# A change to a kernel

A Trainium2 kernel in raw Bass. Each change is traced through the code before it is run; then its result is given, and at the end why.

## The inputs

From the reference program:

~~~python
kernel_name = 'mk_perceiver_d1_seqx_r8_d2a0ea'
~~~

The reference program's inputs, by name, type and shape:

~~~text
x: float32 [128, 32, 128]
ctx_768: float32 [128, 257, 96]
L0_xattn_Wq: float32 [128, 1024]
L0_xattn_Wk: float32 [96, 1024]
L0_xattn_Wv: float32 [96, 1024]
L0_xattn_Wo: float32 [1024, 128]
L0_xattn_bo: float32 [128]
L0_attn_mix_k: float32 [1, 1, 128]
L0_attn_mix_v: float32 [1, 1, 128]
L0_attn_mix_r: float32 [1, 1, 128]
L0_attn_W_key: float32 [128, 128]
L0_attn_W_value: float32 [128, 128]
L0_attn_W_receptance: float32 [128, 128]
L0_attn_W_output: float32 [128, 128]
L0_attn_time_decay: float32 [16]
L0_attn_time_first: float32 [16]
L0_ffn_Wr: float32 [8, 128]
L0_ffn_br: float32 [8]
L0_ffn_W1: float32 [8, 512, 128]
L0_ffn_b1: float32 [8, 512]
L0_ffn_W2: float32 [8, 128, 512]
L0_ffn_b2: float32 [8, 128]
~~~

## The kernel

This version passes the check below. Parts that the changes do not touch are left out, as marked.

~~~python
from contextlib import ExitStack
import concourse.bass as bass
from concourse import mybir
ALU = mybir.AluOpType
ACT = mybir.ActivationFunctionType
AX = mybir.AxisListType
F32 = mybir.dt.float32
F16 = mybir.dt.float16
I32 = mybir.dt.int32
U32 = mybir.dt.uint32
P = 128
EPS = 1e-5
FMAX = 3.4028234663852886e38
def wait(eng, sem, value):
    if isinstance(value, int) and value <= 0:
        return
    eng.wait_ge(sem, value)
class Chain:
    def __init__(self, eng, sem):
        self.eng, self.sem, self.base, self.count = eng, sem, 0, 0
    def at(self, base):
        self.base, self.count = base, 0
    def link(self, ins):
        self.count += 1
        ins.then_inc(self.sem, 1)
        self.eng.wait_ge(self.sem, self.base + self.count)
    def mark(self, ins):
        self.count += 1
        ins.then_inc(self.sem, 1)
def perceiver_layer_kernel(nc, x, ctx, ctxT, WqT, WkT, WvT, Wo, bo, mixT, W4T, WrT, br, W1T, b1T_d, W2T, b2, out):
    B, N, C = x.shape
    _, M, CC = ctx.shape
    HD = WqT.shape[0]
    H = 16
    D = HD // H
    SCALE = float(D) ** -0.5
    TOK = B * N
    G = TOK // P
    GB = P // N
    QT = H * N // P
    Q = H * N
    MC = M // P
    LAST = M - 1
    assert M == MC * P + 1 and Q == 512
    NP2 = 2
    CH = 8
    CT = G // CH
    SEQ = CT * GB
    T = CT * P
    E = WrT.shape[1]
    FF = W1T.shape[2]
    FC = FF // P
    HS = C // H
    R3 = 3
    MG = 2
    MS = MG * GB
    MT = MG * P
    MCH = G // MG
    LR = R3 * QT
    RW = C + 3
    NT = G + E
    UN = 4
    PK = 8
    NK = NT // PK
    FAR = 1 << 20
    top = ExitStack()
    def sb(name, shape, dt=F32):
        return top.enter_context(nc.sbuf_tensor(name, shape, dt))
    def sem(name):
        return top.enter_context(nc.semaphore(name))
    with top:
        bank = [top.enter_context(nc.psum_tensor(f"bank{i}", [P, 512], F32)) for i in range(8)]
        R = sb("R", [P, G, RW])
        X = R[:, :, 0:C]
        identf = sb("identf", [P, P])
# ... lines 76 to 92 left out
        NQ = 4
        GQ = G // NQ
# ... lines 95 to 161 left out
        s_cTh = sem("s_cTh")
        s_z = [sem(f"s_z{i}") for i in range(NP2)]
        s_cT = sem("s_cT")
        s_q = sem("s_q")
        s_qh = sem("s_qh")
        s_ql = sem("s_ql")
        s_S = sem("s_S")
        s_nmax = sem("s_nmax")
        s_exp = sem("s_exp")
        s_rs = sem("s_rs")
        s_pn = sem("s_pn")
        s_ehi = sem("s_ehi")
        s_elo = sem("s_elo")
        s_left = sem("s_left")
        s_L12 = sem("s_L12")
        s_T = sem("s_T")
        s_Th = sem("s_Th")
        s_Tl = sem("s_Tl")
        s_PV = sem("s_PV")
        s_Oh = sem("s_Oh")
        s_Ol = sem("s_Ol")
        s_y = sem("s_y")
        s_res = sem("s_res")
        s_w2 = sem("s_w2")
        s_tab = sem("s_tab")
        s_texp = sem("s_texp")
        s_tdve = sem("s_tdve")
        s_m = {n: sem("m_" + n) for n in ("w", "zero", "stat", "mv", "rs", "rs2", "xd", "xn", "xT", "xc", "k", "v", "r", "ek", "er", "er1", "sum",
                                          "esum", "dx", "mdx", "xm", "ekv", "fab", "cs", "st", "scl", "sst", "dn", "num", "dm",
                                          "rec", "o", "y", "res", "stat3")}
        s_w3 = sem("s_w3")
        s_w3r = [sem(f"s_w3r{h}") for h in range(4)]
        s_w3h = sem("s_w3h")
# ... lines 195 to 207 left out
        s_store = [sem(f"s_store{u}") for u in range(4)]
        s_t = {n: sem("t_" + n) for n in ("xn", "xT", "xh", "xl", "h", "hr", "hh", "hl", "y", "yb", "out")}
        block = top.enter_context(nc.Block())
        arena = ExitStack()
        def asb(name, shape, dt=F32):
            return arena.enter_context(nc.sbuf_tensor(name, shape, dt))
        x1h = asb("x1h", [P, TOK], F16)
        x1l = asb("x1l", [P, TOK], F16)
        bob = asb("bob", [P, C])
        Ahi = asb("Ahi", [P, H, CC], F16)
        Alo = asb("Alo", [P, H, CC], F16)
        Bhi = asb("Bhi", [CC, H, C], F16)
        Blo = asb("Blo", [CC, H, C], F16)
        raw = asb("raw", [P, NP2, GB, MC, CC])
        NC8 = NP2 * GB
        chi = asb("chi", [P, NC8, MC, CC], F16)
        clo = asb("clo", [P, NC8, MC, CC], F16)
        c256 = asb("c256", [P, CC])
        c256h = asb("c256h", [P, CC], F16)
        c256l = asb("c256l", [P, CC], F16)
        rawT = asb("rawT", [CC, NP2, GB, M])
        Z = asb("Z", [P, NP2, GB, QT, CC], F16)
        MP = M + 1
        cT = asb("cT", [CC, 4, 2, MP], F16)
        qh = asb("qh", [CC, NP2, GB, Q], F16)
        ql = asb("ql", [CC, NP2, GB, Q], F16)
        nmax = asb("nmax", [P, NP2, QT])
        sums = asb("sums", [P, NP2, QT])
        rsum = asb("rsum", [P, NP2, QT])
        Pe = asb("Pe", [P, NP2, QT, M])
        Pn = asb("Pn", [P, NP2, QT, M])
        e12p = asb("e12p", [P, NP2, P], F16)
        Th = asb("Th", [P, NP2, MC, Q], F16)
        Tl = asb("Tl", [P, NP2, MC, Q], F16)
        L12 = asb("L12", [P, NP2, P], F16)
        Oh = asb("Oh", [CC, NP2, H, P], F16)
        Ol = asb("Ol", [CC, NP2, H, P], F16)
        warena = ExitStack()
        wqT = warena.enter_context(nc.sbuf_tensor("wqT", [P, H // 2, P], F32))
        wkT = warena.enter_context(nc.sbuf_tensor("wkT", [P, H // 2, CC], F32))
        wvT = warena.enter_context(nc.sbuf_tensor("wvT", [P, H // 2, CC], F32))
        wo_r = warena.enter_context(nc.sbuf_tensor("wo_r", [P, H // 2, C], F32))
        warena.close()
        arena.close()
        late = ExitStack()
        def lsb(name, shape, dt=F32):
            return late.enter_context(nc.sbuf_tensor(name, shape, dt))
        w1r = lsb("w1r", [P, E, FF])
        w2fr = lsb("w2fr", [P, E, FF])
# ... lines 257 to 279 left out
        before = lsb("before", [P, G, E])
# ... lines 281 to 297 left out
        hh = lsb("hh", [P, UN, FC, P], F16)
        hl = lsb("hl", [P, UN, FC, P], F16)
        yb = lsb("yb", [P, UN, C + 1])
        yout = lsb("yout", [P, UN, C])
# ... lines 302 to 304 left out
        zdram = nc.dram_tensor("last_rows", [R3, B, CC], F16, kind="Internal").ap()
        SB = (0, 1, 2, 0)
        xt_dram = x.rearrange("(g b) n c -> (b n) g c", b=GB)
        out_rows = out.rearrange("b n c -> (b n) c")
        sorted_rows = nc.dram_tensor("sorted_rows", [NT * P, RW], F32, kind="Internal").ap()
        ctx_main = ctx[:, 0:MC * P, :].rearrange("b (p s) c -> p b s c", s=MC)
        def heads(buf, k):
            return buf[:, :, :].rearrange("p (q two) c -> p two q c", two=2)[:, k % 2, 4 * (k // 2):4 * (k // 2) + 4, :]
        def where(it, j):
            return 8 * it + j, 2 * it + j // GB, j % GB, (j // GB) % NP2
        def pe_scores(n, par, b, s4, tiles):
            wait(nc.tensor, s_cTh, n + 1)
            wait(nc.tensor, s_cT, n + 1)
            for t in tiles:
                wait(nc.tensor, s_exp, QT * n + 1 if t == 3 else QT * (n - 1) + (t or 3) + 1)
                for k, (w, c) in enumerate(((qh, 0), (qh, 1), (ql, 0))):
                    last = nc.tensor.matmul(bank[SB[t]][:, 0:M], w[:, par, b, t * P:(t + 1) * P],
                                            cT[:, s4, c, 0:M], start=(k == 0), stop=(k == 2))
                last.then_inc(s_S, 1)
        QB = (0, 1, 2, 3)
        def pe_q(k, c, tok, b=3, free=None):
            wait(nc.tensor, s_ql, k if free is None else free)
            for hh in range(QT):
                h = QT * c + hh
                for k, (w, a) in enumerate(((Ahi, x1h), (Ahi, x1l), (Alo, x1h))):
                    last = nc.tensor.matmul(bank[b][0:CC, hh * P:(hh + 1) * P], w[:, h, :], a[:, tok],
                                            start=(k == 0), stop=(k == 2))
            last.then_inc(s_q, 1)
        def pe_pv(n, par, s8, gp, b, pairs):
            wait(nc.tensor, s_Ol, n)
            k = 0
            for w, p, s in ((chi, Th, s_Th), (clo, Th, None), (chi, Tl, s_Tl)):
                for c in range(MC):
                    if s is not None:
                        wait(nc.tensor, s, MC * n + c + 1)
                    nc.tensor.matmul(bank[6][0:CC, :], w[:, s8, c, :], p[:, par, c, :], start=(k == 0), stop=False)
                    k += 1
            wait(nc.tensor, s_L12, n + 1)
            if b == 0:
                wait(nc.tensor, s_z[gp], 16 * QT * pairs)
            for t in range(QT):
                last = nc.tensor.matmul(bank[6][0:CC, t * P:(t + 1) * P], Z[:, gp, b, t, :], L12[:, par, :],
                                        start=False, stop=(t == QT - 1))
            last.then_inc(s_PV, 1)
        def pe_y(n, part, par):
            wait(nc.tensor, s_res, n - 5)
            if n_static(n) == 5:
                wait(nc.tensor, s_abl, 8)
            for h in range(part * QT, part * QT + QT):
                for k, (o, w) in enumerate(((Oh, Bhi), (Oh, Blo), (Ol, Bhi))):
                    last = nc.tensor.matmul(bank[7][:, 512 - C:512], o[:, par, h, :], w[:, h, :],
                                            start=(h == part * QT and k == 0), stop=(h == part * QT + QT - 1 and k == 2))
            last.then_inc(s_y, 1)
        def pe_probsT(n, par, c):
            wait(nc.tensor, s_Tl, MC * (n - 1) + c + 1)
            for t in range(QT):
                last = nc.tensor.transpose(bank[4 + c][:, t * P:(t + 1) * P], Pn[:, par, t, c * P:(c + 1) * P],
                                           identf[:, :])
            last.then_inc(s_T, 1)
        def n_static(n):
            return n if isinstance(n, int) else None
        def exists(n, last=B):
            return not isinstance(n, int) or 0 <= n < last
        def pe_step(it, j):
            n, g, jj, gp = where(it, j)
            if exists(n + 1):
                if (j + 1) % GB == 0:
                    wait(nc.tensor, s_ql, n + 5)
                pe_scores(n + 1, ((j + 1) // GB) % NP2, (j + 1) % GB, (j + 1) % 4, (0, 1, 2))
            if exists(n + 5):
                pe_mix_free(it, j)
                pe_q(n + 5, (j + 1) % GB, bass.ds(P * (g + 1 + (jj + 1) // GB), P))
            if exists(n + 1):
                pe_scores(n + 1, ((j + 1) // GB) % NP2, (j + 1) % GB, (j + 1) % 4, (3,))
            if exists(n - 1):
                pe_pv(n - 1, (j - 1) % NP2, (j - 1) % NC8, ((j - 1) // GB) % NP2, (j - 1) % GB,
                      it + 1 + (j - 1) // NC8)
            if exists(n - 5):
                if jj == 1:
                    wait(nc.tensor, s_Ol, GB * g)
                wait(nc.tensor, s_L12, n if n_static(n) is None else min(n, B))
                pe_y(n, (jj + 3) % GB, gp if jj == 0 else 1 - gp)
            if exists(n):
                wait(nc.tensor, s_elo, n + 1)
                wait(nc.tensor, s_L12, n)
                nc.tensor.transpose(bankh[7][:, 0:P], e12p[:, n_par(j), :], ident[:, :]).then_inc(s_left, 1)
                wait(nc.tensor, s_pn, n + 1)
                pe_probsT(n, n_par(j), 0)
            pe_mix(it, j, n)
            pe_early(n)
            if exists(n):
                pe_probsT(n, n_par(j), 1)
        def chunk(it, back):
            c = it - back
            return c if exists(c, MCH) else None
        UNIT = {4: 1, 6: 2, 8: 3, 10: 4, 12: 5, 14: 6, 20: 7}
        def pe_early(n):
            n = n_static(n)
            if n is not None and -1 <= n < 3:
                k = n + 1
                wait(nc.tensor, s_ql, n + 6)
                wait(nc.tensor, s_wvo, 32)
                for a in range(4):
                    lo, pair = (k % 2) * D, k // 2 * 4 + a
                    last = nc.tensor.matmul(bank[3][0:CC, a * C:(a + 1) * C], wvT[lo:lo + D, pair, :],
                                            wo_r[lo:lo + D, pair, :], start=True, stop=True)
                last.then_inc(s_ab, 1)
            if n in UNIT:
                wait(nc.tensor, s_ql, n + 6)
                wait(nc.tensor, s_xn1, UNIT[n] + 1)
                pe_norm_T(UNIT[n] % 2, 3, s_x1T)
        def act_early(n):
            n = n_static(n)
            if n is not None and -1 <= n < 3:
                k = n + 1
                wait(nc.scalar, s_ab, 5 + k)
                nc.scalar.activation(heads(Bhi, k), bank[3][0:CC, :].rearrange("p (a c) -> p a c", a=4), ACT.Copy)\
                    .then_inc(s_abh, 1)
            if n in UNIT:
# ... lines 424 to 432 left out
        def act_x1h(u):
            wait(nc.scalar, s_x1T, u + 1)
            nc.scalar.activation(x1h[:, T * u:T * (u + 1)], bank[3][:, :], ACT.Copy).then_inc(s_x1h, 1)
        def dve_x1l(u):
            wait(nc.vector, s_x1h, u + 1)
            nc.vector.tensor_tensor(x1l[:, T * u:T * (u + 1)], bank[3][:, :], x1h[:, T * u:T * (u + 1)],
                                    ALU.subtract).then_inc(s_x1l, 1)
        def dve_moments1(groups):
            for k in groups:
                if k % GQ == 0:
                    nc.vector.wait_ge(s_x[k // GQ], 16)
                nc.vector.bn_stats(stats[:, k, :], X[:, k, :]).then_inc(s_ln, 1)
            for k in groups:
                nc.vector.wait_ge(s_ln, k + 1)
                nc.vector.bn_aggr(mv1[:, k, :], stats[:, k, :]).then_inc(s_mv1, 1)
        def dve_norm1(u):
            wait(nc.vector, s_x1T, u - 1)
            wait(nc.vector, s_rst1, u // 2 + 1)
            for t in range(CT):
                k = CT * u + t
                last = nc.vector.tensor_scalar(xn[:, u % 2, t, :], X[:, k, :], mv1[:, k, 0:1], rst1[:, k:k + 1],
                                               ALU.subtract, ALU.mult)
            last.then_inc(s_xn1, 1)
# ... lines 456 to 482 left out
        def dve_early_end(n):
            n = n_static(n)
            if n is not None and -1 <= n < 3:
                k = n + 1
                wait(nc.vector, s_abh, 5 + k)
                nc.vector.tensor_tensor(heads(Blo, k), bank[3][0:CC, :].rearrange("p (a c) -> p a c", a=4),
                                        heads(Bhi, k), ALU.subtract).then_inc(s_abl, 1)
            if n in UNIT:
                dve_x1l(UNIT[n])
# ... lines 492 to 509 left out
        def pool_bo(u):
            wait(nc.gpsimd, s_bob, 16)
            wait(nc.gpsimd, s_xn1, u + 1)
            xc = X[:, CT * u:CT * (u + 1), :]
            nc.gpsimd.tensor_tensor(xc, xc, bob[:, :].unsqueeze(1).broadcast_to([P, CT, C]), ALU.add).then_inc(s_bo, 1)
        def pool_early(n):
            n = n_static(n)
            if n in (2, 6, 10):
                pool_rstd1({2: 1, 6: 2, 10: 3}[n])
            if n in UNIT:
                pool_bo(UNIT[n])
            if n == 3:
                pool_tables()
        def pool_tables():
            nc.gpsimd.iota(tt[:, :], pattern=[[1, N + 1]], base=0, channel_multiplier=0,
                           allow_small_or_imprecise_dtypes=True).then_inc(s_tab, 1)
            nc.gpsimd.memset(onesn[:, :], 1.0).then_inc(s_tab, 1)
            nc.gpsimd.memset(blk[:, :], 1.0).then_inc(s_tab, 1)
# ... lines 528 to 557 left out
        def pe_mix_bank(it, j, n):
            if exists(n + 5):
                wait(nc.tensor, s_ql, n + 6)
            else:
                wait(nc.tensor, s_ql, B)
                pe_mix_free(it, j)
        def pe_mix(it, j, n):
            if j == -1 and chunk(it, 2) is not None:
                c = it - 2
                pe_mix_bank(it, j, n)
                wait(nc.tensor, s_m["xn"], c + 1)
                for t in range(MG):
                    last = nc.tensor.transpose(bank[3][:, t * P:(t + 1) * P], xn2[:, t, :], identf[:, :])
                last.then_inc(s_m["xT"], 1)
            if j == 0 and chunk(it, 2) is not None:
                c = it - 2
                pe_mix_bank(it, j, n)
                wait(nc.tensor, s_m["xc"], c + 1)
                if n_static(it) == 2:
                    wait(nc.tensor, s_m["w"], 2)
                    wait(nc.tensor, s_tab, 5)
                    wait(nc.tensor, s_w2, 32)
                nc.tensor.matmul(bank[3][:, 0:MT], wka[:, :], xT33[:, :, 1:N + 1], start=True, stop=False)
                nc.tensor.matmul(bank[3][:, 0:MT], wkb[:, :], xT33[:, :, 0:N], start=False, stop=True)\
                    .then_inc(s_m["k"], 1)
            if j == 5 and chunk(it, 3) is not None:
                c = it - 3
                pe_mix_bank(it, j, n)
                wait(nc.tensor, s_m["o"], c + 1)
                for t in range(MG):
                    last = nc.tensor.matmul(bank[3][:, t * P:(t + 1) * P], oT[:, t * P:(t + 1) * P],
                                            w2T[:, 3, :], start=True, stop=True)
                last.then_inc(s_m["y"], 1)
            if j == 1 and chunk(it, 2) is not None:
                c = it - 2
                pe_mix_bank(it, j, n)
                wait(nc.tensor, s_m["ek"], c + 1)
                nc.tensor.matmul(bank[3][:, 0:MT], blk[:, :], ek[:, :], start=True, stop=True).then_inc(s_m["sum"], 1)
            if j == 2 and chunk(it, 2) is not None:
                c = it - 2
                pe_mix_bank(it, j, n)
                wait(nc.tensor, s_m["xm"], c + 1)
                nc.tensor.matmul(bank[3][:, 0:MT], w2T[:, 1, :], xm[:, 0, :], start=True, stop=True).then_inc(s_m["v"], 1)
            if j == 3 and chunk(it, 2) is not None:
                c = it - 2
                pe_mix_bank(it, j, n)
                wait(nc.tensor, s_m["xm"], c + 1)
                nc.tensor.matmul(bank[3][:, 0:MT], w2T[:, 2, :], xm[:, 1, :], start=True, stop=True).then_inc(s_m["r"], 1)
        def n_par(j):
            return j % NP2
        def act_step(it, j):
            n, g, jj, gp = where(it, j)
            if exists(n - 1):
                wait(nc.scalar, s_PV, n - 2)
                for c in range(MC):
                    wait(nc.scalar, s_T, MC * (n - 1) + c + 1)
                    nc.scalar.activation(Th[:, n_par(j - 1), c, :], bank[4 + c][:, :], ACT.Copy).then_inc(s_Th, 1)
            for t in range(QT):
                if t == 2 and exists(n + 4):
                    if (j + 4) % GB == 0:
                        wait(nc.scalar, s_ctxT[((j + 4) // GB) % NP2],
                             16 * (it + 1 + ((j + 4) // GB - ((j + 4) // GB) % NP2) // NP2))
                    act_cT(n + 4, (j + 4) % 4, ((j + 4) // GB) % NP2, (j + 4) % GB)
                if exists(n + 1):
                    if t == 0:
                        wait(nc.scalar, s_elo, n)
                    wait(nc.scalar, s_nmax, QT * (n + 1) + t + 1)
                    nc.scalar.activation(Pe[:, n_par(j + 1), t, :], bank[SB[t]][:, 0:M], ACT.Exp,
                                         bias=nmax[:, n_par(j + 1), t:t + 1],
                                         accum_out=sums[:, n_par(j + 1), t:t + 1]).then_inc(s_exp, 1)
                if t == 2 and exists(n + 5):
                    act_q(n + 5, (gp + 1 + (jj + 1) // GB) % NP2, (j + 1) % GB)
            if exists(n - 1):
                if (j - 1) % GB == 0:
                    wait(nc.scalar, s_y, GB * (g - 1))
                wait(nc.scalar, s_PV, n)
                nc.scalar.activation(Oh[:, ((j - 1) // GB) % NP2, :, ((j - 1) % GB) * N:((j - 1) % GB + 1) * N],
                                     bank[6][0:CC, :].rearrange("p (h t) -> p h t", h=H), ACT.Copy).then_inc(s_Oh, 1)
            act_mix(it, j)
            act_early(n)
        def act_cT(n, s4, par, b):
            wait(nc.scalar, s_S, QT * (n - 3))
            nc.scalar.activation(cT[:, s4, 0, 0:M], rawT[:, par, b, :], ACT.Copy).then_inc(s_cTh, 1)
        def act_mix(it, j):
            if j == -1 and chunk(it, 2) is not None:
# ... lines 643 to 645 left out
                wait(nc.scalar, s_m["xT"], c + 1)
                nc.scalar.activation(xT33[:, :, 1:N + 1], time(bank[3][:, 0:MT]), ACT.Copy).then_inc(s_m["xc"], 1)
            if j == 0 and chunk(it, 2) is not None:
                c = it - 2
# ... lines 650 to 652 left out
            if j == 1 and chunk(it, 2) is not None:
# ... lines 654 to 656 left out
                wait(nc.scalar, s_m["sum"], c + 1)
                nc.scalar.activation(esum[:, :], bank[3][:, 0:MT], ACT.Copy).then_inc(s_m["esum"], 1)
            if j == 3 and chunk(it, 2) is not None:
                c = it - 2
# ... lines 661 to 664 left out
                wait(nc.scalar, s_m["er"], c + 1)
                nc.scalar.activation(er1[:, :], er[:, :], ACT.Copy, bias=1.0).then_inc(s_m["er1"], 1)
        def q_view(buf, par, c):
            return buf[:, par, :, c * P:(c + 1) * P].rearrange("p b (h t) -> p h b t", h=QT)
        def act_q(k, par, c, b=3):
            wait(nc.scalar, s_q, k + 1)
            wait(nc.scalar, s_S, QT * (k - c) - QT * GB)
            nc.scalar.activation(q_view(qh, par, c), bank[b][0:CC, :].rearrange("p (h b t) -> p h b t", h=QT, b=GB),
                                 ACT.Copy).then_inc(s_qh, 1)
        def dve_q(k, par, c, b=3):
            wait(nc.vector, s_qh, k + 1)
            nc.vector.tensor_tensor(q_view(ql, par, c), bank[b][0:CC, :].rearrange("p (h b t) -> p h b t", h=QT, b=GB),
                                    q_view(qh, par, c), ALU.subtract).then_inc(s_ql, 1)
        def dve_step(it, j):
            n, g, jj, gp = where(it, j)
            for kind, t in (("max", 0), ("max", 1), ("low", 0), ("max", 2), ("low", 1), ("max", 3)):
                if kind == "low" and exists(n - 1):
                    wait(nc.vector, s_Th, MC * (n - 1) + t + 1)
                    nc.vector.tensor_tensor(Tl[:, n_par(j - 1), t, :], bank[4 + t][:, :], Th[:, n_par(j - 1), t, :],
                                            ALU.subtract).then_inc(s_Tl, 1)
                if t == 3:
                    dve_stat_waits(it, j, n, g, jj)
                if kind == "max" and exists(n + 1):
                    wait(nc.vector, s_S, QT * (n + 1) + t + 1)
                    nc.vector.tensor_reduce(nmax[:, n_par(j + 1), t:t + 1], bank[SB[t]][:, 0:M], AX.X, ALU.max,
                                            negate=True).then_inc(s_nmax, 1)
            dve_stat(it, j, g, jj, gp)
            dve_mix_a(it, j)
            if jj == 1 and exists(g - 2, G):
                wait(nc.vector, s_m["stat"], g - 1)
            if exists(n + 5):
                dve_q(n + 5, (gp + 1 + (jj + 1) // GB) % NP2, (j + 1) % GB)
            if jj == 1 and exists(g - 2, G):
                nc.vector.bn_aggr(mv[:, gp, :], stats2[:, gp, :]).then_inc(s_m["mv"], 1)
            dve_mix_b(it, j)
            dve_early(n)
            if exists(n + 1):
                wait(nc.vector, s_exp, QT * (n + 2))
                wait(nc.vector, s_pn, n)
                nc.vector.reciprocal(rsum[:, n_par(j + 1), :], sums[:, n_par(j + 1), :]).then_inc(s_rs, 1)
            dve_mix_c(it, j)
            if exists(n):
                wait(nc.vector, s_left, n + 1)
                wait(nc.vector, s_PV, n - 1)
                nc.vector.tensor_copy(L12[:, n_par(j), :], bankh[7][:, 0:P]).then_inc(s_L12, 1)
            if exists(n - 5):
                wait(nc.vector, s_y, n - 4)
                tile = X[:, bass.ds(g - (2 if jj == 0 else 1), 1), :].rearrange("p o c -> p (o c)")
                nc.vector.tensor_tensor(tile, tile, bank[7][:, 512 - C:512], ALU.add).then_inc(s_res, 1)
            if exists(n - 1):
                wait(nc.vector, s_Oh, n)
                sl = (slice(None), ((j - 1) // GB) % NP2, slice(None), slice(((j - 1) % GB) * N, ((j - 1) % GB + 1) * N))
                nc.vector.tensor_tensor(Ol[sl], bank[6][0:CC, :].rearrange("p (h t) -> p h t", h=H), Oh[sl],
                                        ALU.subtract).then_inc(s_Ol, 1)
            dve_mix_end(it, j)
            dve_early_end(n)
        def dve_stat_waits(it, j, n, g, jj):
            if jj == 1 and exists(g - 2, G):
                wait(nc.vector, s_res, GB * (g - 1))
                wait(nc.vector, s_m["mv"], g - 3)
                wait(nc.vector, s_m["xd"], it - 1)
            if j == 6 and chunk(it, 3) is not None:
                wait(nc.vector, s_m["res"], it - 2)
        def dve_stat(it, j, g, jj, gp):
            if jj == 1 and exists(g - 2, G):
                nc.vector.bn_stats(stats2[:, gp, :],
                                   X[:, bass.ds(g - 2, 1), :].rearrange("p o c -> p (o c)")).then_inc(s_m["stat"], 1)
            if j == 6 and chunk(it, 3) is not None:
                c = it - 3
                for t in range(MG):
                    nc.vector.bn_stats(stats[:, bass.ds(MG * c + t, 1), :].rearrange("p o s -> p (o s)"),
                                       X[:, bass.ds(MG * c + t, 1), :].rearrange("p o c -> p (o c)")).then_inc(s_m["stat3"], 1)
        def dve_scans(c, k, half):
            wait(nc.vector, s_m["st"], 2 * c - 1 + k)
            wait(nc.vector, s_m["fab"], 2 * c + 1 + k)
            for b in range(half * MS // 2, (half + 1) * MS // 2):
                last = nc.vector.tensor_tensor_scan(cs[:, 1 - k, b, 1:N + 1], onesn[:, :],
                                                    fab[:, 1 - k, b * N:(b + 1) * N], 0.0, ALU.mult, ALU.add)
            last.then_inc(s_m["cs"], 1)
        def dve_state(c, k):
            wait(nc.vector, s_m["sst"], 2 * c)
            wait(nc.vector, s_m["st"], 2 * c + 1 + k)
            nc.vector.tensor_scalar(scl[:, 1 - k, :], sraw[:, 1 - k, :], -FMAX, FMAX, ALU.max, ALU.min)\
                .then_inc(s_m["scl"], 1)
            wait(nc.vector, s_m["scl"], 2 * c + 1 + k)
            nc.vector.scalar_tensor_tensor(sst[:, 1 - k, :], sraw[:, 1 - k, :], FMAX, scl[:, 1 - k, :],
                                           ALU.is_le, ALU.mult).then_inc(s_m["sst"], 1)
        def dve_mix_a(it, j):
            if j in (3, 4) and chunk(it, 2) is not None:
                dve_scans(it - 2, j - 3, 0)
            if j in (5, 6) and chunk(it, 2) is not None:
                dve_state(it - 2, j - 5)
            if j == -1 and chunk(it, 3) is not None:
                c = it - 3
                wait(nc.vector, s_m["dm"], c)
                wait(nc.vector, s_m["esum"], c + 1)
                wait(nc.vector, s_m["sst"], 2 * c + 1)
                nc.vector.scalar_tensor_tensor(den[:, :], esum[:, :], nlw[:, 1:2], sst[:, 1, :], ALU.mult, ALU.add)\
                    .then_inc(s_m["dn"], 1)
# ... lines 764 to 777 left out
        def dve_mix_c(it, j):
            if j == 0 and chunk(it, 3) is not None:
                c = it - 3
                wait(nc.vector, s_m["o"], c)
                wait(nc.vector, s_m["dm"], c + 1)
                nc.vector.reciprocal(rec[:, :], denm[:, :]).then_inc(s_m["rec"], 1)
        def dve_mix_end(it, j):
# ... lines 785 to 790 left out
            if j == 2 and chunk(it, 2) is not None:
# ... lines 792 to 796 left out
                nc.vector.tensor_tensor(ekv[:, :], ek[:, :], bank[3][:, 0:MT], ALU.mult).then_inc(s_m["ekv"], 1)
        def pool_prep(n, s8, par, b):
            wait(nc.gpsimd, s_PV, n - 7)
            nc.gpsimd.tensor_tensor(chi[:, s8, :, :], raw[:, par, b, :, :],
                                    one[:, 0:1].unsqueeze(2).broadcast_to([P, MC, CC]), ALU.mult)\
                .then_inc(s_chi, 1)
            wait(nc.gpsimd, s_chi, n + 1)
            nc.gpsimd.tensor_tensor(clo[:, s8, :, :], raw[:, par, b, :, :], chi[:, s8, :, :], ALU.subtract)\
                .then_inc(s_clo, 1)
        def pool_cT(n, s4, par, b):
            wait(nc.gpsimd, s_cTh, n + 1)
            nc.gpsimd.tensor_tensor(cT[:, s4, 1, 0:M], rawT[:, par, b, :], cT[:, s4, 0, 0:M], ALU.subtract)\
                .then_inc(s_cT, 1)
        def pool_step(it, j):
            n, g, jj, gp = where(it, j)
            if exists(n + 1):
                wait(nc.gpsimd, s_rs, n + 2)
                wait(nc.gpsimd, s_T, MC * n)
                par = n_par(j + 1)
                nc.gpsimd.tensor_tensor(Pn[:, par, :, :], Pe[:, par, :, :],
                                        rsum[:, par, :].unsqueeze(2).broadcast_to([P, QT, M]), ALU.mult)\
                    .then_inc(s_pn, 1)
                wait(nc.gpsimd, s_pn, n + 2)
                wait(nc.gpsimd, s_left, n)
                lastcol = Pn[:, par, :, LAST:M].rearrange("p t o -> p (t o)")
                e12 = e12p[:, par, 0:LR].rearrange("p (r t) -> p r t", t=QT)
                nc.gpsimd.tensor_tensor(e12[:, 0:R3:2, :], lastcol.unsqueeze(1).broadcast_to([P, 2, QT]),
                                        one[:, 0:1].unsqueeze(2).broadcast_to([P, 2, QT]), ALU.mult).then_inc(s_ehi, 1)
                wait(nc.gpsimd, s_ehi, n + 2)
                nc.gpsimd.tensor_tensor(e12[:, 1, :], lastcol, e12[:, 0, :], ALU.subtract).then_inc(s_elo, 1)
            if exists(n + 4):
                if (j + 4) % GB == 0:
                    wait(nc.gpsimd, s_ctx[((j + 4) // GB) % NP2], 16 * (it + 1 + ((j + 4) // GB - ((j + 4) // GB) % NP2) // NP2))
                pool_prep(n + 4, (j + 4) % NC8, ((j + 4) // GB) % NP2, (j + 4) % GB)
                if (j + 4) % GB == 0:
                    wait(nc.gpsimd, s_ctxT[((j + 4) // GB) % NP2],
# ... lines 833 to 836 left out
        def pool_mix(it, j):
# ... lines 838 to 855 left out
            if j == 6 and chunk(it, 1) is not None:
                c = it - 1
                nc.gpsimd.tensor_tensor(xd[:, :, :], X[:, bass.ds(MG * c, MG), :],
                                        mv[:, :, 0:1].broadcast_to([P, MG, C]), ALU.subtract).then_inc(s_m["xd"], 1)
                wait(nc.gpsimd, s_m["rs2"], c + 1)
                wait(nc.gpsimd, s_m["xd"], c + 1)
# ... lines 862 to 902 left out
        LIT = B // 8
        def pipeline(eng, step):
            for i in range(4):
                for j in range(-1, 7):
                    step(i, j)
            with eng.Fori(4, LIT - 1) as it:
                for j in range(-1, 7):
                    step(it, j)
            for j in range(-1, 7):
                step(LIT - 1, j)
            for j in range(-1, 5):
                step(LIT, j)
        def drain_mix(step):
            for j in range(5, 7):
                step(LIT, j)
            for j in range(-1, 7):
                step(LIT + 1, j)
            for j in range(-1, 7):
                step(LIT + 2, j)
        def time(a):
            return a.rearrange("p (s n) -> p s n", n=N)
        def over_seqs(a):
            return a.unsqueeze(1).broadcast_to([P, MS, N])
        def over_tiles(eng, step, routed=True):
            packs, experts = {}, {}
            def expert(s):
                q, digit = divmod(s, PK)
                if q not in packs:
                    packs[q] = eng.value_load(pk[0:1, q:q + 1], min_val=0, max_val=E ** PK - 1)
                if s not in experts:
                    experts[s] = (packs[q] // E ** digit) % E
                return experts[s]
            for it in range(NT // UN + 2):
                for u in range(1 - UN, 1):
                    step(it, u, lambda v: expert(UN * it + v))
        def dve_var(chain):
            chain.mark(nc.vector.tensor_tensor(tmpv[:, :], stats[:, :, 1], stats[:, :, 4], ALU.add))
            chain.mark(nc.vector.tensor_tensor(std[:, :], stats[:, :, 1], stats[:, :, 4], ALU.subtract))
            chain.link(nc.vector.tensor_tensor(rst[:, :], stats[:, :, 2], stats[:, :, 5], ALU.add))
            chain.mark(nc.vector.tensor_scalar(mean[:, :], tmpv[:, :], 0.5, None, ALU.mult))
            chain.link(nc.vector.scalar_tensor_tensor(varp[:, :], std[:, :], 0.25, std[:, :], ALU.mult, ALU.mult))
            chain.link(nc.vector.tensor_scalar(tmpv[:, :], rst[:, :], 1.0 / C, EPS, ALU.mult, ALU.add))
        def dve_rstd(chain):
            nc.vector.tensor_tensor(varp[:, :], varp[:, :], tmpv[:, :], ALU.add).then_inc(s_var, 1)
            nc.vector.wait_ge(s_var, 1)
            nc.vector.wait_ge(s_std, 1)
            chain.link(nc.vector.reciprocal(rst[:, :], std[:, :]))
            chain.link(nc.vector.tensor_tensor(tmpv[:, :], rst[:, :], rst[:, :], ALU.mult))
            chain.link(nc.vector.tensor_tensor(tmpv[:, :], tmpv[:, :], varp[:, :], ALU.mult))
            chain.link(nc.vector.tensor_scalar(tmpv[:, :], tmpv[:, :], -0.5, 1.5, ALU.mult, ALU.add))
            chain.link(nc.vector.tensor_tensor(rst[:, :], rst[:, :], tmpv[:, :], ALU.mult))
        def act_std():
            nc.scalar.wait_ge(s_var, 1)
            nc.scalar.activation(std[:, :], varp[:, :], ACT.Sqrt).then_inc(s_std, 1)
        def dve_norm(i, par, s):
            for t in range(CT):
                k = CT * i + t
                last = nc.vector.tensor_scalar(xn[:, par, t, :], X[:, bass.ds(k, 1), :].rearrange("p o c -> p (o c)"),
                                               mean[:, bass.ds(k, 1)],
                                               rst[:, bass.ds(k, 1)], ALU.subtract, ALU.mult)
            last.then_inc(s, 1)
        def pe_norm_T(par, b, s):
            for t in range(CT):
                last = nc.tensor.transpose(bank[b][:, t * P:(t + 1) * P], xn[:, par, t, :], identf[:, :])
            last.then_inc(s, 1)
        @block.sync
        def _(sp):
            GX = G // NQ
            def load_x(i):
                sp.dma_start(X[:, GX * i:GX * (i + 1), :], xt_dram[:, GX * i:GX * (i + 1), :]).then_inc(s_x[i], 16)
            def load_ctx(g, par):
                b0 = GB * g
                wait(sp, s_clo, GB * (g - 1))
                wait(sp, s_cT, GB * (g - 1))
                sp.dma_start(rawT[:, par, :, :], ctxT[bass.ds(b0, GB), :, :].rearrange("b c m -> c b m"))\
                    .then_inc(s_ctxT[par], 16)
                sp.dma_start(raw[:, par, :, 0:MC, :], ctx_main[:, bass.ds(b0, GB), :, :]).then_inc(s_ctx[par], 16)
            def load_z(g, par):
                wait(sp, s_PV, GB * (g - 1))
                for t in range(QT):
                    sp.dma_start(Z[t:LR:QT, par, :, t, :], zdram[:, bass.ds(GB * g, GB), :]).then_inc(s_z[par], 16)
# ... lines 984 to 986 left out
            sp.dma_start(c256[:, :], ctx[:, LAST, :]).then_inc(s_c256, 16)
            load_ctx(0, 0)
            load_ctx(1, 1)
            sp.dma_start(bob[:, :], bo.rearrange("(o c) -> o c", o=1).broadcast_to([P, C])).then_inc(s_bob, 16)
            sp.dma_start(wvT[:, :, :], WvT.rearrange("(a p) c -> p a c", p=P)).then_inc(s_wvo, 16)
            sp.dma_start(wo_r[:, :, :], Wo.rearrange("(a p) c -> p a c", p=P)).then_inc(s_wvo, 16)
            sp.wait_ge(s_ch, 2)
            for r, part in enumerate((c256h, c256h, c256l)):
                sp.dma_start(zdram[r], part[:, :]).then_inc(s_zd, 16)
            for i in range(1, NQ):
                load_x(i)
            sp.dma_start(w2T[:, :, :], W4T).then_inc(s_w2, 16)
            sp.dma_start(mix[:, :], mixT).then_inc(s_w2, 16)
            sp.wait_ge(s_zd, 16 * R3)
            sp.wait_ge(s_raw0, 2)
            load_z(0, 0)
            load_z(1, 1)
            with sp.Fori(1, G // 2) as i:
                for par in range(NP2):
                    load_ctx(2 * i + par, par)
                    load_z(2 * i + par, par)
            sp.wait_ge(s_res, GB * G)
            sp.dma_start(wrT[:, :], WrT).then_inc(s_small, 16)
            sp.dma_start(b1T[:, :], b1T_d).then_inc(s_small, 16)
            sp.dma_start(brb[:, :], br.rearrange("(o e) -> o e", o=1).broadcast_to([P, E])).then_inc(s_w3, 16)
            sp.dma_start(b2b[:, :, 0:C], b2.rearrange("(o e) d -> o e d", o=1).broadcast_to([P, E, C])).then_inc(s_w3, 16)
            sp.wait_ge(s_ftab, 8)
            sp.dma_start(sorted_rows.rearrange("(t p) c -> p t c", p=P),
                         fill[:, :].unsqueeze(1).broadcast_to([P, NT, RW])).then_inc(s_fill, 16)
            for h in range(4):
                e2 = slice(E // 4 * h, E // 4 * (h + 1))
                sp.dma_start(w1r[:, e2, :], W1T[:, e2, :]).then_inc(s_w3r[h], 16)
                sp.dma_start(w2fr[:, e2, :], W2T[:, e2, :]).then_inc(s_w3r[h], 16)
            sp.wait_ge(s_sorted, 16 * G)
            def load_tile(s, u):
                wait(sp, s_t["xn"], s - UN + 1)
                wait(sp, s_t["yb"], s - UN + 1)
                sp.dma_start(xs[:, u, :], sorted_rows[bass.ds(P * s, P), :]).then_inc(s_xs[u], 16)
            for u in range(UN):
                load_tile(u, u)
            with sp.Fori(1, NT // UN) as i:
                for u in range(UN):
                    load_tile(UN * i + u, u)
# ... lines 1030 to 1032 left out
        def _(pool):
            nc.gpsimd.memset(identf[:, :], 0.0).then_inc(s_id, 1)
            nc.gpsimd.memset(one[:, :], 1.0).then_inc(s_id, 1)
            pool.wait_ge(s_id, 2)
            nc.gpsimd.affine_select(out=identf[:, :], in_=identf[:, :], compare_op=ALU.not_equal, fill=1.0,
                                    base=0, pattern=[[-1, P]], channel_multiplier=1).then_inc(s_const, 1)
            for i, value in enumerate((EPS, -0.5, 1.5)):
                nc.gpsimd.memset(consts[:, i, :], value).then_inc(s_m["zero"], 1)
            pool.wait_ge(s_const, 1)
            nc.gpsimd.tensor_copy(ident[:, :], identf[:, :]).then_inc(s_const, 1)
            nc.gpsimd.memset(e12p[:, :, :], 0.0).then_inc(s_raw0, 1)
            pool.wait_ge(s_m["zero"], 3)
# ... lines 1045 to 1048 left out
            pool.wait_ge(s_ch, 1)
            nc.gpsimd.tensor_tensor(c256l[:, :], c256[:, :], c256h[:, :], ALU.subtract).then_inc(s_ch, 1)
            nc.gpsimd.memset(Z[:, :, :, :, :], 0.0).then_inc(s_raw0, 1)
            for b in range(GB - 1):
# ... lines 1053 to 1060 left out
            nc.gpsimd.iota(desc[:, :], pattern=[[-1, E]], base=E, channel_multiplier=0,
                           allow_small_or_imprecise_dtypes=True).then_inc(s_m["zero"], 1)
            nc.gpsimd.memset(tri[:, :], 1.0).then_inc(s_ftab, 1)
            nc.gpsimd.memset(onesh[:, :], 1.0).then_inc(s_ftab, 1)
# ... lines 1065 to 1067 left out
            nc.gpsimd.iota(kk[:, :, :], pattern=[[0, E], [P, G]], base=0, channel_multiplier=0,
                           allow_small_or_imprecise_dtypes=True).then_inc(s_ftab, 1)
            nc.gpsimd.iota(ti[:, :, :], pattern=[[1, NT], [0, E]], base=0, channel_multiplier=0,
                           allow_small_or_imprecise_dtypes=True).then_inc(s_ftab, 1)
            pool.wait_ge(s_ftab, 7)
            nc.gpsimd.iota(fill[:, C:C + 1], pattern=[[1, 1]], base=FAR, channel_multiplier=1,
                           allow_small_or_imprecise_dtypes=True).then_inc(s_ftab, 1)
            nc.gpsimd.iota(R[:, :, C], pattern=[[P, G]], base=0, channel_multiplier=1,
                           allow_small_or_imprecise_dtypes=True).then_inc(s_ftab, 1)
            pool.wait_ge(s_ftab, 9)
            nc.gpsimd.affine_select(out=tri[:, :], in_=tri[:, :], compare_op=ALU.is_gt, fill=0.0, base=0,
# ... lines 1079 to 1106 left out
        def _(act):
# ... lines 1108 to 1120 left out
            for i in range(CH):
                act.wait_ge(s_f["xT"], i + 1)
                wait(act, s_f["rt"], i - 1)
                nc.scalar.activation(x3T[:, i % 2, :], bank[4 * (i % 2)][:, :], ACT.Copy).then_inc(s_f["xc"], 1)
            for k in range(2 * E):
                dst, src = ((W1h, w1r), (W2h, w2fr))[k % 2]
                act.wait_ge(s_w3r[k // 4], 32)
                nc.scalar.activation(dst[:, k // 2, :], src[:, k // 2, :], ACT.Copy).then_inc(s_w3h, 1)
            act.wait_ge(s_te, 1)
            act.wait_ge(s_f["lg"], CH)
            def act_tile(it, u, expert):
                s = UN * it + u
                if exists(s, NT):
                    v = u % 2
                    e = expert(u)
                    wait(act, s_t["hl"], s - 1)
                    wait(act, s_t["h"], s + 1)
                    act.wait_ge(s_small, 32)
# ... lines 1139 to 1142 left out
                if exists(s + 2, NT):
                    wait(act, s_t["h"], s + 1)
                    wait(act, s_t["xT"], s + 3)
                    nc.scalar.activation(xsh[:, u % 2, :], bank[u % 2][:, 0:P], ACT.Copy).then_inc(s_t["xh"], 1)
                if exists(s, NT):
                    wait(act, s_t["y"], s - 3)
                    wait(act, s_t["hr"], s + 1)
                    nc.scalar.activation(hh[:, u % UN, :, :], hr[:, u % 2, :, :], ACT.Copy).then_inc(s_t["hh"], 1)
            over_tiles(act, act_tile)
        def pe_warm(count):
            for _ in range(count):
                nc.tensor.matmul(bank[2][:, 0:P], identf[:, :], identf[:, :], start=True, stop=True)
        @block.tensor
        def _(pe):
# ... lines 1157 to 1191 left out
            for k, m in enumerate((tri, onesh)):
                nc.tensor.matmul(bank[2 + k][:, 0:G * E], m[:, :], hot[:, :, :].rearrange("p g e -> p (g e)"),
                                 start=True, stop=True).then_inc(s_cnt, 1)
            pe.wait_ge(s_f["lg"], CH)
            pe.wait_ge(s_te, 1)
            def pe_tile(it, u, expert):
# ... lines 1198 to 1210 left out
                if exists(s + 2, NT):
                    wait(pe, s_t["xn"], s + 3)
                    wait(pe, s_t["xl"], s + 1)
                    nc.tensor.transpose(bank[v][:, 0:P], xsn[:, v, :], identf[:, :]).then_inc(s_t["xT"], 1)
                if exists(s - 2, NT):
                    e = expert(u - 2)
                    wait(pe, s_t["hl"], s - 1)
                    wait(pe, s_t["out"], s - 3)
                    pe.wait_ge(s_w3l, 2 * E)
# ... lines 1220 to 1227 left out
        def _(dve):
            dve_moments1(range(GQ))
            for k in range(4):
                dve.wait_ge(s_abh, k + 1)
                nc.vector.scalar_tensor_tensor(heads(Alo, k), bank[4 + k][:, 0:4 * CC].rearrange("p (a c) -> p a c", a=4),
                                               SCALE, heads(Ahi, k), ALU.mult, ALU.subtract).then_inc(s_abl, 1)
                if k == 0:
                    dve_norm1(0)
# ... lines 1236 to 1303 left out
            def dve_tile(it, u, expert):
# ... lines 1305 to 1311 left out
                if exists(s + 3, NT):
# ... lines 1313 to 1315 left out
                    nc.vector.tensor_scalar(xsn[:, v, :], xs[:, w, 0:C], xs[:, w, C + 1:C + 2], xs[:, w, C + 2:C + 3],
                                            ALU.subtract, ALU.mult).then_inc(s_t["xn"], 1)
                if exists(s, NT):
                    wait(dve, s_t["y"], s - 3)
                    wait(dve, s_t["hh"], s + 1)
                    nc.vector.tensor_tensor(hl[:, u % UN, :, :], hr[:, u % 2, :, :], hh[:, u % UN, :, :], ALU.subtract)\
                        .then_inc(s_t["hl"], 1)
                if exists(s - 2, NT):
                    v, w = u % 2, (u - 2) % UN
# ... lines 1325 to 1331 left out
_OUTS = [((128, 32, 128), 'float32')]
def kernel(**inputs):
# ... lines 1334 to 1339 left out
    B, M, CC = ctx.shape
    C = given['x'].shape[2]
    main = ctx[:, :M - 1].reshape(B, (M - 1) // 2, 2, CC).transpose(0, 3, 2, 1).reshape(B, CC, M - 1)
    w1, w2 = given['L0_ffn_W1'], given['L0_ffn_W2']
    E, FF, _ = w1.shape
    FC = FF // C
# ... lines 1346 to 1358 left out
    for i, a in enumerate(laid):
        a = _np.ascontiguousarray(a)
        arrays[f"in_{i}_dram"] = a
        args.append(nc.dram_tensor(f"in_{i}_dram", a.shape, _mybir.dt.from_np(a.dtype), kind="ExternalInput").ap())
    for i, (shape, dtype) in enumerate(_OUTS):
        dt = _mybir.dt.from_np(_np.dtype(dtype))
        args.append(nc.dram_tensor(f"out_{i}_dram", shape, dt, kind="ExternalOutput").ap())
# ... lines 1366 to 1369 left out
~~~

## The check

Each version is built for the chip and then run in the instruction-level simulator with its race detector on. The run must end, and the outputs must be finite and agree with the reference within bounds. A version can fail by a data race, a semaphore race, a deadlock, NaN or inf, wrong values, a read of memory that it has not written, or a refusal by the build. The simulator fills memory that was never written with NaN and refuses most reads of bytes that still belong to an earlier tile. The race detector takes semaphore waits and drains, with what follows from them, as order. Queue order serves between TensorE's matmuls and transposes, except in the row-tile case below; on another engine it does not order a compute instruction's write after an earlier compute instruction's read, whatever the distance. It also counts as data races, when nothing orders them, two engines on one PSUM bank and 32-partition quadrant, reads included; two matmuls from different row tiles of one tiling mode into one bank and quadrant; and two Pool instructions in which different Q7 cores both read or both write the same 16 partitions, the cores being counted from each operand's start partition. A wait on an engine's compute instruction covers its earlier compute instructions. Most reads of SBUF or PSUM bytes last written under another tensor's name are refused, padding included.

## Change 1, to the kernel above

~~~diff
--- before.py
+++ after.py
@@ -175,8 +175,8 @@
         s_left = sem("s_left")
         s_L12 = sem("s_L12")
         s_T = sem("s_T")
-        s_Th = sem("s_Th")
-        s_Tl = sem("s_Tl")
+        s_Ph = sem("s_Ph")
+        s_Pl = sem("s_Pl")
         s_PV = sem("s_PV")
         s_Oh = sem("s_Oh")
         s_Ol = sem("s_Ol")
@@ -237,8 +237,8 @@
         Pe = asb("Pe", [P, NP2, QT, M])
         Pn = asb("Pn", [P, NP2, QT, M])
         e12p = asb("e12p", [P, NP2, P], F16)
-        Th = asb("Th", [P, NP2, MC, Q], F16)
-        Tl = asb("Tl", [P, NP2, MC, Q], F16)
+        PHL = asb("PHL", [P, NP2, 2, 2, 2, MC * P], F16)
+        PT = asb("PT", [P, NP2, 2, 2 * 2 * MC, P], F16)
         L12 = asb("L12", [P, NP2, P], F16)
         Oh = asb("Oh", [CC, NP2, H, P], F16)
         Ol = asb("Ol", [CC, NP2, H, P], F16)
@@ -333,11 +333,11 @@
         def pe_pv(n, par, s8, gp, b, pairs):
             wait(nc.tensor, s_Ol, n)
             k = 0
-            for w, p, s in ((chi, Th, s_Th), (clo, Th, None), (chi, Tl, s_Tl)):
+            wait(nc.tensor, s_T, 32 * (n + 1))
+            for w, hl in ((chi, 0), (clo, 0), (chi, 1)):
                 for c in range(MC):
-                    if s is not None:
-                        wait(nc.tensor, s, MC * n + c + 1)
-                    nc.tensor.matmul(bank[6][0:CC, :], w[:, s8, c, :], p[:, par, c, :], start=(k == 0), stop=False)
+                    p = PT[:, par, :, :, :].rearrange("p h (l t c) r -> p h l t c r", l=2, t=2)
+                    nc.tensor.matmul(bank[6][0:CC, :], w[:, s8, c, :], p[:, :, hl, :, c, :], start=(k == 0), stop=False)
                     k += 1
             wait(nc.tensor, s_L12, n + 1)
             if b == 0:
@@ -355,12 +355,6 @@
                     last = nc.tensor.matmul(bank[7][:, 512 - C:512], o[:, par, h, :], w[:, h, :],
                                             start=(h == part * QT and k == 0), stop=(h == part * QT + QT - 1 and k == 2))
             last.then_inc(s_y, 1)
-        def pe_probsT(n, par, c):
-            wait(nc.tensor, s_Tl, MC * (n - 1) + c + 1)
-            for t in range(QT):
-                last = nc.tensor.transpose(bank[4 + c][:, t * P:(t + 1) * P], Pn[:, par, t, c * P:(c + 1) * P],
-                                           identf[:, :])
-            last.then_inc(s_T, 1)
         def n_static(n):
             return n if isinstance(n, int) else None
         def exists(n, last=B):
@@ -388,12 +382,8 @@
                 wait(nc.tensor, s_elo, n + 1)
                 wait(nc.tensor, s_L12, n)
                 nc.tensor.transpose(bankh[7][:, 0:P], e12p[:, n_par(j), :], ident[:, :]).then_inc(s_left, 1)
-                wait(nc.tensor, s_pn, n + 1)
-                pe_probsT(n, n_par(j), 0)
             pe_mix(it, j, n)
             pe_early(n)
-            if exists(n):
-                pe_probsT(n, n_par(j), 1)
         def chunk(it, back):
             c = it - back
             return c if exists(c, MCH) else None
@@ -607,11 +597,12 @@
             return j % NP2
         def act_step(it, j):
             n, g, jj, gp = where(it, j)
-            if exists(n - 1):
-                wait(nc.scalar, s_PV, n - 2)
-                for c in range(MC):
-                    wait(nc.scalar, s_T, MC * (n - 1) + c + 1)
-                    nc.scalar.activation(Th[:, n_par(j - 1), c, :], bank[4 + c][:, :], ACT.Copy).then_inc(s_Th, 1)
+            if exists(n):
+                wait(nc.scalar, s_T, 32 * (n - 1))
+                wait(nc.scalar, s_pn, n + 1)
+                for h in range(2):
+                    nc.scalar.activation(PHL[:, n_par(j), h, 0, :, :], Pn[:, n_par(j), 2 * h:2 * h + 2, 0:MC * P], ACT.Copy)\
+                        .then_inc(s_Ph, 1)
             for t in range(QT):
                 if t == 2 and exists(n + 4):
                     if (j + 4) % GB == 0:
@@ -678,10 +669,10 @@
         def dve_step(it, j):
             n, g, jj, gp = where(it, j)
             for kind, t in (("max", 0), ("max", 1), ("low", 0), ("max", 2), ("low", 1), ("max", 3)):
-                if kind == "low" and exists(n - 1):
-                    wait(nc.vector, s_Th, MC * (n - 1) + t + 1)
-                    nc.vector.tensor_tensor(Tl[:, n_par(j - 1), t, :], bank[4 + t][:, :], Th[:, n_par(j - 1), t, :],
-                                            ALU.subtract).then_inc(s_Tl, 1)
+                if kind == "low" and exists(n):
+                    wait(nc.vector, s_Ph, 2 * n + t + 1)
+                    nc.vector.tensor_tensor(PHL[:, n_par(j), t, 1, :, :], Pn[:, n_par(j), 2 * t:2 * t + 2, 0:MC * P],
+                                            PHL[:, n_par(j), t, 0, :, :], ALU.subtract).then_inc(s_Pl, 1)
                 if t == 3:
                     dve_stat_waits(it, j, n, g, jj)
                 if kind == "max" and exists(n + 1):
@@ -811,7 +802,7 @@
             n, g, jj, gp = where(it, j)
             if exists(n + 1):
                 wait(nc.gpsimd, s_rs, n + 2)
-                wait(nc.gpsimd, s_T, MC * n)
+                wait(nc.gpsimd, s_Pl, 2 * n)
                 par = n_par(j + 1)
                 nc.gpsimd.tensor_tensor(Pn[:, par, :, :], Pe[:, par, :, :],
                                         rsum[:, par, :].unsqueeze(2).broadcast_to([P, QT, M]), ALU.mult)\
@@ -1001,10 +992,20 @@
             sp.wait_ge(s_raw0, 2)
             load_z(0, 0)
             load_z(1, 1)
-            with sp.Fori(1, G // 2) as i:
-                for par in range(NP2):
-                    load_ctx(2 * i + par, par)
-                    load_z(2 * i + par, par)
+            def sp_step(it, j):
+                n, g, jj, gp = where(it, j)
+                if exists(n):
+                    wait(sp, s_PV, n - 1)
+                    for h in range(2):
+                        wait(sp, s_Pl, 2 * n + h + 1)
+                        sp.nop()
+                        sp.dma_start(PT[:, n_par(j), h, :, :], PHL[:, n_par(j), h, :, :, :], transpose=True)\
+                            .then_inc(s_T, 16)
+                if jj == 0 and exists(g + 2, G) and (n_static(n) is None or g >= 0):
+                    load_ctx(g + 2, gp)
+                if jj == 1 and exists(g + 1, G) and (n_static(n) is None or g >= 1):
+                    load_z(g + 1, 1 - gp)
+            pipeline(sp, sp_step)
             sp.wait_ge(s_res, GB * G)
             sp.dma_start(wrT[:, :], WrT).then_inc(s_small, 16)
             sp.dma_start(b1T[:, :], b1T_d).then_inc(s_small, 16)
~~~

### Trace

1. Hunks, in order.
 - `s_Th`, `s_Tl` become `s_Ph`, `s_Pl`.
 - `Th`, `Tl` become `PHL` [P,2,2,2,2,256] and `PT` [P,2,2,8,128], both F16.
 - `pe_pv` waits `s_T` at 32*(n+1) and reads `PT` as moving operand into bank 6.
 - `pe_probsT` and its two calls go, with banks 4 and 5 and the waits on `s_Tl` and `s_pn`.
 - `act_step` writes the high half of `PHL`; its waits on `s_PV` n-2 and the old `s_T` go.
 - `dve_step` writes the low half and increments `s_Pl`.
 - `pool_step` waits `s_Pl` 2*n instead of `s_T` MC*n.
 - SP runs the pipeline: two DMA transposes per n on `s_T`, then `load_ctx` and `load_z`.

2. Layout. M = 257, MC = 2, QT = 4. `PHL[:, par, h]` is [128,2,2,256], or 1024 halfwords: position l*512 + t*256 + c*128 + p. Blocks of 128 give k = 4l + 2t + c, which matches `(l t c)` in `pe_pv`. The selected operand is h, t, r = 2*2*128 = 512 columns in order 2h+t, the same as Q order. If the transpose writes block k to `PT[:, ..., k, :]`, values agree with the old `Th` and `Tl`. The operand is F16 in SBUF and the output is one full bank, so it is legal for TensorE.

3. DMA legality. The Trainium skill requires a DMA transpose to be issued by SP or ACT, with a 2-byte dtype, an SBUF destination and a partition count that is a multiple of 16. SP, F16, `PT` and 128 partitions meet that. All transposes in the printed lines come from SP, so the hazard of two transposing streams does not arise. The skill does not say how a 4-D source is folded; no fault follows from the printed lines.

4. Space. `Th` and `Tl` took 2*2*512*2 = 4096 bytes each. `PHL` is 2*2*2*2*256*2 = 8192 and `PT` is 2*2*8*128*2 = 8192. Growth is 8 KiB. The top and late totals are left out in part, so no total can be formed.

5. Who writes before the first read? For n = 0, ACT writes l = 0 for h = 0,1 after `s_pn` >= 1. DVE writes l = 1 after `s_Ph` 1 and 2, and SP waits `s_Pl` 1 and 2. DVE's wait on `s_Ph` places ACT's write before the DMA. `PT` is fully written by two DMAs before PE's wait of 32. No unwritten byte is read if the count means what it says.

6. Pool overwrites `Pn` for n+1 on the slot of n-1. DVE's low reads are covered by `s_Pl` 2*n, and ACT's reads by the `s_Ph` wait behind them. Pool's own earlier read of `lastcol` for n-1 lost the path through the old `s_T`. Is it still ordered? `s_rs` n+2 follows `s_exp` QT*(n+2), and ACT's exponentials for n+1 follow `wait(nc.scalar, s_elo, n)`. That covers both reads by the pool, so this closes.

7. SP loads. At n = 0 (g = 0, jj = 0), `load_ctx(2, 0)` waits `s_clo` >= 4, which pool_step reaches by n = -1. Its data is for batch 8, prepared at step 4. At n = 4 comes `load_ctx(3, 1)`. At n = 5, `load_z(2, 0)` waits `s_PV` >= 4, and the transpose of n = 5 already waited for 4. In the middle, it = 14 gives g = 28, 29 and loads 30, 31. For it = 15, g+2 = 32 is skipped while `load_z(31, 1)` at g = 30 runs. For it = 16, only j = -1 (n = 127) issues transposes. Every group is loaded once.

8. Deadlock? The transpose n needs PV(n-2), then `s_Pl` from DVE step n. ACT's high part of n needs transpose n-2 and Pn(n), made in pool step n-1. PE's PV(n-1) in step n needs transpose n-1, which needs only PV(n-3). No cycle appears; `load_ctx` waits also look backwards only.

9. What reuses the slots? `PT` slot n%2 is rewritten after `s_PV` n-1, meaning PV(n-2) is complete. `PHL` slot n%2 is rewritten after `s_T` >= 32*(n-1), intended to mean both transposes of n-2 are complete. Both depend on the meaning of counts on `s_T`, which needs its own test.

10. Can the wait for 32*n be met by different increments? Four DMAs matter: (n-1, h0), (n-1, h1), (n, h0), (n, h1), all `.then_inc(s_T, 16)`. Before issuing n, SP runs `wait(sp, s_PV, n - 1)` and `wait(sp, s_Pl, 2 * n + h + 1)`. The first shows PV(n-2) done, hence transposes through n-2. The second leads to ACT's `wait(nc.scalar, s_T, 32 * (n - 1))`, again through n-2. Neither waits for transpose n-1.

11. Numbers for n = 1. SP issues (0,h0) and (0,h1). DMA (1,h0) needs `s_PV` >= 0, which is dropped by `wait`, and `s_Pl` >= 3. DVE's low(1,0) needs `s_Ph` 3; ACT needs `s_T` >= 0 and `s_pn` 2. Pool's Pn(1) in step 0 needs `s_rs` 2 and `s_Pl` 0. DVE step 1 needs scores for batch 2, which PE issues ahead of `pe_pv(0)` in its step 1. Nothing in that chain waits `s_T` at 32. So (1,h0) may be in flight beside (0,h1).

12. PE waits `s_T` >= 32 for `pe_pv(0)`. It can be met by (0,h0) plus (1,h0), or by parts of three DMAs, while (0,h1) has not landed. The Trainium skill's DMA page says completion is not FIFO per issuing engine, and that two DMAs in flight on one semaphore can pass the earlier wait early. `sp.nop()` waits for no DMA and closes nothing. For a middle trip, n = 40, the wait of 1280 has the same four candidates. At the end, n = 127 still overlaps n = 126. The unchanged loads differ: `s_ctx[par]` and `s_z[par]` are one per slot, and their reissue follows consumption.

13. ACT's wait at 32*(n-1) has the same ambiguity between transposes n-2 and n-1, so reuse of `PHL` also rests on it. That would appear as a semaphore race at ACT's wait too.

14. Removed ACT wait on `s_PV` n-2: `Oh` keeps `s_y` and `s_PV` n, and bank 6 keeps `s_Ol`. The PE waits on `s_pn` and `s_Tl` that went with `pe_probsT` and its calls served only the deleted transposes of `Pn`. `pe_mix_free` and parts of the mix code are left out and carry no weight here.

15. Weighing: layout, loads and progress hold on the printed lines. The shared `s_T` lets increments of batch n meet the wait for batch n-1 from the first pair onward. The likely first report is a semaphore race; a data race on `PT` follows from the same gap. Some chance remains that same-queue DMA completions are taken as ordered, or that the builder objects to the transpose's shape.

Verdict before the run: it fails with a semaphore race (chance of passing: 27 in 100).

### Result

The version failed with a semaphore race.

~~~text
SemaphoreRace: PE (I-5853) waits for semaphore $150 s_T >= 32, which can be met by SP (I-84) (incremented it to 16), SP (I-87) (incremented it to 32) and also by SP (I-87) (incremented it to 32), SP (I-94) (incremented it to 48): on hardware the wait may pass after either.
~~~

## Trying a fix

Steps 10 to 12 found it: PE's `s_T` >= 32 counts I-84 and I-87, batch 0's transposes, while I-94, batch 1's first, also increments. One semaphore per slot in `s_T`, with ACT's wait of step 13 recounted, makes each later increment follow the wait.

~~~diff
--- before.py
+++ after.py
@@ -175,5 +175,5 @@
         s_left = sem("s_left")
         s_L12 = sem("s_L12")
-        s_T = sem("s_T")
+        s_T = [sem(f"s_T{i}") for i in range(NP2)]
         s_Ph = sem("s_Ph")
         s_Pl = sem("s_Pl")
@@ -334,5 +334,5 @@
             wait(nc.tensor, s_Ol, n)
             k = 0
-            wait(nc.tensor, s_T, 32 * (n + 1))
+            wait(nc.tensor, s_T[par], 16 * (n - par + 2))
             for w, hl in ((chi, 0), (clo, 0), (chi, 1)):
                 for c in range(MC):
@@ -599,5 +599,5 @@
             n, g, jj, gp = where(it, j)
             if exists(n):
-                wait(nc.scalar, s_T, 32 * (n - 1))
+                wait(nc.scalar, s_T[n_par(j)], 16 * (n - n_par(j)))
                 wait(nc.scalar, s_pn, n + 1)
                 for h in range(2):
@@ -1001,5 +1001,5 @@
                         sp.nop()
                         sp.dma_start(PT[:, n_par(j), h, :, :], PHL[:, n_par(j), h, :, :, :], transpose=True)\
-                            .then_inc(s_T, 16)
+                            .then_inc(s_T[n_par(j)], 16)
                 if jj == 0 and exists(g + 2, G) and (n_static(n) is None or g >= 0):
                     load_ctx(g + 2, gp)
~~~

Each slot gains 32 per batch. PE's count for n is 16*(n - par + 2); ACT's for n-2 is 16*(n - par). Slot increments for n+2 follow `s_PV` n+1, after PE's wait; those for n follow `s_Pl` and `s_Ph`, after ACT's wait. One semaphore more should fit. Remaining risks are a use of `s_T` in a left-out line, the folding of the transpose, and an order lost with `pe_probsT`; they look smaller than the closed gap. Chance of passing: 80 in 100.

The patched version passed the check.

The run confirms that one semaphore per slot closes the reported race; the patched version was not run on a chip. It cures the fault. ACT's recounted wait was not tested alone. Transposes of neighbouring batches may still overlap; the cost is one more semaphore. The message gives no source lines, but its counts 16, 32 and 48 match the first three increments of `s_T` that SP issues: batch 0's two transposes and batch 1's first.

## Why change 1 failed

The deciding rule is in the Trainium skill's DMA page: completion is not FIFO per issuing engine, and two DMAs in flight on one semaphore can let the wait for the earlier one pass early. Before the change `s_T` was incremented by transposes on TensorE, which complete in program order, so a cumulative count named its batch. A chip would be harmed: PE could read stale `PT`, and ACT could overwrite `PHL` too soon.

The trace in hindsight. The forecast was right. Steps 10 to 12 decided it. One inference in step 10 is too strong: PV(n-2) being done, or ACT's wait having passed, does not show the transposes through n-2 complete, because those waits at 32*(n-1) can themselves be met by increments of the transposes of n-1. Its conclusion that neither path waits for transpose n-1 holds, and so do steps 11 and 12. The result settles the doubt in step 15 whether DMA completions on one queue count as ordered: they do not. The patched version, which passed, settles that the builder accepts the transpose and that the layout values of step 2 agree with the reference. It also shows that the whole fits, though step 4 could form no total. The second ambiguity, ACT's wait in step 13, was not run separately; the patched version removes it with per-slot waits.

To carry over. When engine work that signalled in order becomes DMAs on one cumulative semaphore, check that the next DMA on that semaphore is issued only after the consumer's wait for the earlier ones has passed, or only after those earlier DMAs have completed; double-buffered slots whose DMAs can be in flight together need a semaphore per slot where a wait counts only one slot's DMAs.
